# A change to a kernel

A Trainium2 kernel in raw Bass. Each change is traced through the code before it is run; then its result is given, and at the end why.

## The inputs

The reference program's inputs, by name, type and shape:

~~~text
L0_attn_a_x: float32 [8, 256, 128]
L0_attn_a_Wq: float32 [128, 128]
L0_attn_a_Wk: float32 [128, 128]
L0_attn_a_Wv: float32 [128, 128]
L0_attn_a_Wo: float32 [128, 128]
L0_attn_b_w_qkv: float32 [128, 3072]
L0_attn_b_w_out: float32 [1024, 128]
L0_ffn_gate_w: float32 [8, 128]
L0_ffn_gate_b: float32 [8]
L0_ffn_w1: float32 [8, 256, 128]
L0_ffn_b1: float32 [8, 256]
L0_ffn_w3: float32 [8, 256, 128]
L0_ffn_b3: float32 [8, 256]
L0_ffn_w2: float32 [8, 128, 128]
L0_ffn_b2: float32 [8, 128]
L0_ffn_sw1: float32 [256, 128]
L0_ffn_sb1: float32 [256]
L0_ffn_sw3: float32 [256, 128]
L0_ffn_sb3: float32 [256]
L0_ffn_sw2: float32 [128, 128]
L0_ffn_sb2: float32 [128]
L1_attn_a_W_Q: float32 [128, 128]
L1_attn_a_W_K: float32 [128, 128]
L1_attn_a_W_V: float32 [128, 128]
L1_attn_a_W_O: float32 [128, 128]
L1_attn_b_W_up: float32 [128, 256]
L1_attn_b_b_up: float32 [256]
L1_attn_b_conv_w: float32 [128, 3]
L1_attn_b_conv_b: float32 [128]
L1_attn_b_W_delta: float32 [128, 128]
L1_attn_b_b_delta: float32 [128]
L1_attn_b_W_B: float32 [128, 64]
L1_attn_b_b_B: float32 [64]
L1_attn_b_W_C: float32 [128, 64]
L1_attn_b_b_C: float32 [64]
L1_attn_b_A_log: float32 [128, 64]
L1_attn_b_D_skip: float32 [128]
L1_attn_b_W_down: float32 [128, 128]
L1_attn_b_b_down: float32 [128]
L1_ffn_gate_w: float32 [32, 128]
L1_ffn_w_gate_up: float32 [32, 128, 128]
L1_ffn_w_down: float32 [32, 64, 128]
L1_ffn_shared_w_gate_up: float32 [128, 128]
L1_ffn_shared_w_down: float32 [64, 128]
~~~

## The kernel

This version passes the check below. Parts that the changes do not touch are left out, as marked.

~~~python
from contextlib import ExitStack
import concourse.bass as bass
from concourse import mybir
LAYERS = 8
PASSES = 4
ALU = mybir.AluOpType
ACT = mybir.ActivationFunctionType
AX_X = mybir.AxisListType.X
F32 = mybir.dt.float32
BF16 = mybir.dt.bfloat16
F32R = mybir.dt.float32r
P = 128
T = 512
NT = T // P
L = 256
NB = T // L
H = 16
DA = 8
DB = 64
# ... lines 20 to 142 left out
class Chain:
    def __init__(self, sem):
        self.sem, self.count = sem, 0
    def on(self, engine):
        def link(ins):
            self.count += 1
            ins.then_inc(self.sem, 1)
            engine.wait_ge(self.sem, self.count)
        return link
# ... lines 152 to 263 left out
def prepare_scalar(k, act, s, p, n):
# ... lines 265 to 270 left out
    if n == 1:
        act.wait_ge(s["n_var"], p + 1)
        k.table(act, "natural_log_exp_and_others")
        act.activation(k.sq[:], k.bank[7][:], ACT.Ln, bias=k.c("eps")).then_inc(s["n_ln"], 1)
        act.wait_ge(s["n_ln"], p + 1)
        act.activation(k.sq[:], k.sq[:], ACT.Exp, scale=-0.5).then_inc(s["n_rstd"], 1)
# ... lines 277 to 309 left out
def route_exp(act, s, p, buf):
    act.wait_ge(s["r_diff"], p + 1)
    act.activation(buf["exp"][:], buf["diff"][:], ACT.Exp).then_inc(s["r_exp"], 1)
def route_vector(k, dve, s, link, buf, p, n, experts, choices, bias, seg, cap):
# ... lines 314 to 327 left out
    if n == 1:
        dve.wait_ge(s["r_exp"], p + 1)
        link(dve.tensor_reduce(buf["sum"][:], buf["exp"][:], AX_X, ALU.add))
        link(dve.reciprocal(buf["sum"][:], buf["sum"][:]))
# ... lines 332 to 346 left out
    if n == 3:
# ... lines 348 to 350 left out
        if cap:
            link(dve.tensor_reduce(buf["sum"][:], cw, AX_X, ALU.add))
            link(dve.reciprocal(buf["sum"][:], buf["sum"][:]))
            link(dve.tensor_tensor(cw, cw, spread(buf["sum"][:], full, 2), ALU.mult))
    if n == 4:
        if cap:
            dve.wait_ge(s["r_count"], p + 1)
            link(dve.tensor_tensor(buf["rank"][:], logits, spread(buf["base"], full, 1), ALU.add))
            link(dve.tensor_scalar(buf["rank"][:], buf["rank"][:], float(CAP), None, ALU.is_le))
            link(dve.tensor_tensor(buf["base"], buf["base"], k.bank[7][:, NT * E:(NT + 1) * E], ALU.add))
            link(dve.tensor_tensor(cw, cw, buf["rank"][:], ALU.mult))
        link(dve.tensor_copy(part(0), buf["cw"][:]))
        link(dve.tensor_tensor(buf["rest"][:], buf["cw"][:], part(0), ALU.subtract))
        link(dve.tensor_copy(part(1), buf["rest"][:]))
        link(dve.tensor_tensor(buf["rest"][:], buf["rest"][:], part(1), ALU.subtract))
        dve.tensor_copy(part(2), buf["rest"][:]).then_inc(s["r_split"], 1)
    if n == 5:
        dve.wait_ge(s["r_turned"], p + 1)
        rows = 3 * W
        dve.tensor_copy(buf["rows"][0:rows, p % 2, :], k.bank[7][:].bitcast(BF16)[0:rows, 0:T]) \
            .then_inc(s["r_rows"], 1)
def route_buffers(sb, experts, width, base):
    full = [P, NT, experts]
    buf = {n: sb("r_" + n, full) for n in ("diff", "exp", "score", "over", "equal", "rank")}
    buf["best"] = sb("r_best", [P, NT, 8])
    buf["top"], buf["sum"] = sb("r_top", [P, NT]), sb("r_sum", [P, NT])
    buf["cw"], buf["rest"] = sb("r_cw", [P, NT, width]), sb("r_rest", [P, NT, width])
    buf["split"] = sb("r_split", [P, NT, 3 * width], BF16)
    buf["rows"] = sb("r_rows", [P, 2, T], BF16)
    buf["mask"] = sb("r_mask", full, BF16)
    buf["base"] = base
    return buf
def linear_attention(k, number):
    nc = k.nc
    G, N = 0, DA
    ALL = PASSES * N
    width, step = k.up_at[0][1], 4 * P
    cuts = [slice(at, at + step) for at in range(0, width, step)]
    s = k.semaphores("lin", ["q", "k", "links", "q_low", "k_low", "feat", "ksum", "prod", "den", "floor", "inv", "qn",
                             "v", "kv", "state", "weighted", "y", "done", "keep", "up_high", "up_low"] + PREP)
    w = lambda name: k.w(G, name)
    links = Chain(s["links"])
    home, sb = k.room(number)
    q, qn, kk = sb("lin_q", [P, T]), sb("lin_qn", [P, 2, T]), sb("lin_k", [P, 2, T])
    q_low, k_low = sb("lin_q_low", [P, T]), sb("lin_k_low", [P, T])
    ksum, prod, inv = sb("lin_ksum", [P, T]), sb("lin_prod", [P, T]), sb("lin_inv", [P, T])
    def tensor(pe, p, n):
        if n == 0:
            if p == 0:
                pe.wait_ge(k.loaded_first, 16)
            if p >= 1:
                pe.wait_ge(s["n_ln"], p)
            prepare_tensor(k, pe, s, p, 0)
        if n == 1:
            prepare_tensor(k, pe, s, p, 1)
        if n == 2:
            if p == 0:
                pe.wait_ge(k.w_loaded[G], 16)
            pe.wait_ge(s["n_out"], p + 1)
            if p >= 1:
                pe.wait_ge(s["feat"], 2 * p)
            pe.matmul(k.bank[3][:], w("wq"), k.xn[:, p % 2, :], start=True, stop=True).then_inc(s["q"], 1)
            pe.matmul(k.bank[4][:], w("wk"), k.xn[:, p % 2, :], start=True, stop=True).then_inc(s["k"], 1)
        if n == 5:
            if p == 0:
                pe.wait_ge(k.loaded, 16)
            pe.wait_ge(s["prod"], p + 1)
            if p >= 1:
                pe.wait_ge(s["floor"], p)
            pe.matmul(k.bank[5][:], k.c("heads"), prod[:], start=True, stop=True).then_inc(s["den"], 1)
    def scalar(act, p, n):
        link = links.on(act)
        if n == 0:
            if p == 0:
                act.wait_ge(k.loaded_first, 16)
            prepare_scalar(k, act, s, p, 0)
        if n == 1:
            prepare_scalar(k, act, s, p, 1)
        if n == 2:
            if p >= 1:
                act.wait_ge(s["feat"], 2 * p)
            act.wait_ge(s["q"], p + 1)
            link(act.activation(q_low[:], k.bank[3][:], ACT.Relu, scale=-1.0))
            act.activation(q_low[:], q_low[:], ACT.Exp, scale=-1.0).then_inc(s["q_low"], 1)
# ... lines 435 to 440 stand in the diff
        if n == 4:
            pool.wait_ge(s["ksum"], p + 1)
            pool.tensor_tensor(prod[:], ksum[:], q[:], ALU.mult).then_inc(s["prod"], 1)
        if n == 6:
            pool.wait_ge(s["inv"], p + 1)
            pool.tensor_tensor(qn[:, p % 2, :], q[:], inv[:], ALU.mult).then_inc(s["qn"], 1)
    def vector(dve, p, n):
        if n == 3:
            if p == 0:
                dve.wait_ge(k.loaded, 16)
                dve.tensor_copy(k.bank[2][:], k.c("keep")).then_inc(s["keep"], 1)
                dve.wait_ge(s["keep"], 1)
            dve.wait_ge(s["q_low"], p + 1)
            if p >= 1:
                dve.wait_ge(s["qn"], p)
            dve.scalar_tensor_tensor(q[:], k.bank[3][:], 0.0, q_low[:], ALU.max, ALU.add).then_inc(s["feat"], 1)
            dve.wait_ge(s["k_low"], p + 1)
            dve.scalar_tensor_tensor(kk[:, p % 2, :], k.bank[4][:], 0.0, k_low[:], ALU.max, ALU.add) \
                .then_inc(s["feat"], 1)
        if n == 4:
            dve.wait_ge(s["feat"], 2 * p + 2)
            dve.tensor_tensor_scan(ksum[:], k.bank[2][:], kk[:, p % 2, :], 0.0, ALU.mult, ALU.add) \
# ... lines 463 to 471 stand in the diff
        with nc.Block(no_gpsimd_drain=True) as block:
            programs(nxt, block, kv, state, weighted)
    def programs(nxt, block, kv, state, weighted):
        @block.sync
        def _(sp):
            k.zero_stale(sp, s)
        @block.tensor
        def _(pe):
            follow = Following(nxt.tensor, pe, nxt, "lin")
            def ahead(p, n):
                if p < PASSES:
                    tensor(pe, p, n)
                    return
                if n == 0:
                    pe.wait_ge(s["n_ln"], PASSES)
                follow.slot(n)
            def value(g):
                p, e = g // N, g % N
                pe.wait_ge(s["n_out"], p + 1)
                if g >= 2:
                    pe.wait_ge(s["kv"], g - 1)
                pe.matmul(k.bank[g % 2][:], w(f"wv{e}"), k.xn[:, p % 2, :], start=True, stop=True).then_inc(s["v"], 1)
            def project(g):
                p, e = g // N, g % N
                pe.wait_ge(s["weighted"], g + 1)
                if e == 0 and p >= 1:
                    pe.wait_ge(s["done"], p)
                pe.matmul(k.bank[6][:], w(f"wo{e}"), weighted[:, g % 2, :], start=(e == 0), stop=(e == N - 1)) \
                    .then_inc(s["y"], 1)
            value(0)
            value(1)
            for g in range(ALL):
                if g + 2 < ALL:
                    value(g + 2)
                ahead(g // N + 1, g % N)
                if g >= 1:
                    project(g - 1)
            project(ALL - 1)
            follow.rest()
        @block.scalar
        def _(act):
            follow = Following(nxt.scalar, act, nxt, "lin")
            act.wait_ge(k.up_loaded[0], 16)
            for p in range(1, PASSES):
                for n in range(3):
# ... lines 517 to 522 stand in the diff
            follow = Following(nxt.gpsimd, pool, nxt, "lin")
            for g in range(ALL):
                p, e = g // N, g % N
                pool.wait_ge(s["state"], g + 1)
                if e == 0:
                    pool.wait_ge(s["qn"], p + 1)
                if g >= 2:
                    pool.wait_ge(s["y"], g - 1)
                pool.tensor_tensor(weighted[:, g % 2, :], state[:, g % 2, :], qn[:, p % 2, :], ALU.mult) \
                    .then_inc(s["weighted"], 1)
                if p + 1 < PASSES:
                    gpsimd(pool, p + 1, e)
                else:
                    follow.slot(e)
                if e in (2, 5, 7) and p < 3:
                    i = 3 * p + (2, 5, 7).index(e)
                    pool.wait_ge(s["up_high"], i + 1)
                    pool.tensor_tensor(k.up_low[0][:, cuts[i]], k.up_whole[0][:, cuts[i]],
                                       k.up_high[0][:, cuts[i]].bitcast(F32), ALU.subtract).then_inc(s["up_low"], 1)
            follow.rest()
        @block.vector
        def _(dve):
            follow = Following(nxt.vector, dve, nxt, "lin")
            def residual(p):
                dve.wait_ge(s["y"], N * (p + 1))
                dve.tensor_tensor(k.x[:, p, :], k.x[:, p, :], k.bank[6][:], ALU.add).then_inc(s["done"], 1)
            for g in range(ALL):
                p, e = g // N, g % N
                dve.wait_ge(s["v"], g + 1)
                dve.tensor_tensor(kv[:, g % 2, :], k.bank[g % 2][:], kk[:, p % 2, :], ALU.mult).then_inc(s["kv"], 1)
                dve.wait_ge(s["kv"], g + 1)
                if g >= 2:
                    dve.wait_ge(s["weighted"], g - 1)
                dve.tensor_tensor_scan(state[:, g % 2, :], k.bank[2][:], kv[:, g % 2, :], 0.0, ALU.mult, ALU.add) \
                    .then_inc(s["state"], 1)
                if p >= 1 and e == 1:
                    residual(p - 1)
                if p + 1 < PASSES:
                    vector(dve, p + 1, e)
                else:
                    follow.slot(e)
            residual(PASSES - 1)
            follow.rest()
    return Stage(s, home, N, {}, tensor, scalar, gpsimd, vector, run)
def biased_ffn(k, number):
    nc = k.nc
    G, N, W = 1, E0 + 1, E0 + 1
    CW = (4, 6)
    ALL = PASSES * N
    s = k.semaphores("ffn0", ["dve", "h", "cw", "h1", "h3", "gate", "linear", "tanh", "act", "down",
                              "cw_turned", "cw_rows", "summed", "done"] + PREP + ROUTE)
    w = lambda name: k.w(G, name)
    links = Chain(s["dve"])
    home, sb = k.room(number)
    buf = route_buffers(sb, E0, W, None)
    cwr = sb("ffn0_cwr", [P, 2, T])
    x_high, x_low = sb("ffn0_x_high", [P, 2, T], F32R), sb("ffn0_x_low", [P, 2, T], F32R)
    def tensor(pe, p, n):
        if n == 0:
            if p == 0:
                pe.wait_ge(k.loaded, 16)
                pe.wait_ge(k.half_loaded, 16)
                pe.wait_ge(k.w_loaded[G], 16)
            if p >= 1:
                pe.wait_ge(s["cw_rows"], p)
            prepare_tensor(k, pe, s, p, 0)
        if n == 1:
            prepare_tensor(k, pe, s, p, 1)
        if n == 4:
            route_logits(k, pe, s, p, G, E0)
        if n == 7:
            route_turn(k, pe, s, p, buf["split"])
        if n == 8:
            pe.wait_ge(s["r_rows"], p + 1)
            for j in range(NT):
                ins = pe.transpose(k.bank[7][0:W, j * P:(j + 1) * P], buf["cw"][:, j, :], k.c("ident"))
            ins.then_inc(s["cw_turned"], 1)
    def scalar(act, p, n):
        if n == 0:
            prepare_scalar(k, act, s, p, 0)
        if n == 2:
            prepare_scalar(k, act, s, p, 1)
        if n == 3:
            cut_scalar(k, act, s, p, x_high)
        if n == 5:
            route_exp(act, s, p, buf)
        if n == 8:
            act.wait_ge(s["cw_turned"], p + 1)
            act.activation(cwr[0:W, p % 2, :], k.bank[7][0:W, :], ACT.Copy).then_inc(s["cw_rows"], 1)
# ... lines 612 to 614 left out
    def vector(dve, p, n):
        link = links.on(dve)
# ... lines 617 to 634 left out
    def programs(nxt, block, s1, hg, hl, th, p1, a):
# ... lines 636 to 690 left out
        def _(act):
# ... lines 692 to 703 left out
            for g in range(ALL):
# ... lines 705 to 710 left out
                act.activation(th[:, g % 2, :], hg[:, g % 2, :], ACT.Tanh, scale=ALPHA / 2).then_inc(s["tanh"], 1)
# ... lines 712 to 734 left out
        def _(dve):
            link = links.on(dve)
# ... lines 737 to 771 left out
def rotary_attention(k, number):
# ... lines 773 to 779 left out
    s = k.semaphores("rot", ["proj", "roped", "q", "k", "km", "vm", "cleared", "scores", "max", "probs", "turned", "pt", "pv",
                             "links", "inv", "wide", "wide_t", "shares", "ot", "y", "done", "up_high", "up_low"] + PREP)
# ... lines 782 to 815 left out
    def scalar(act, p, n):
        if n == 6:
            prepare_scalar(k, act, s, p, 0)
        if n == 7:
            prepare_scalar(k, act, s, p, 1)
        if n == 13:
            act.wait_ge(s["proj"], 5 * p + 5)
            act.wait_ge(s["cleared"], 1)
            for c in range(4):
                heads = vm[:, p % 2].rearrange("p t (j c) x -> p t j c x", c=4)
                ins = act.activation(heads[:, :, :, c, c * DA:(c + 1) * DA],
                                     k.bank[7][:].rearrange("p (t j c e) -> p t j c e", t=NT, j=4, c=4)[:, :, :, c, :],
                                     ACT.Copy)
            ins.then_inc(s["vm"], 1)
# ... lines 830 to 854 left out
    def run(nxt):
# ... lines 856 to 858 left out
        den, inv = sb("rot_den", [P, 2, NT, H]), sb("rot_inv", [P, NT, H])
# ... lines 860 to 862 left out
        with nc.Block(no_gpsimd_drain=True) as block:
            programs(nxt, block, pin, pt, low, den, inv, wide, shares, ot)
    def programs(nxt, block, pin, pt, low, den, inv, wide, shares, ot):
# ... lines 866 to 953 left out
        def _(act):
# ... lines 955 to 958 left out
            for i in range(ALL):
# ... lines 960 to 963 left out
                if i % NS == 0 and p >= 2:
                    act.wait_ge(s["inv"], p - 1)
                for m in range(2):
                    for t in range(2):
                        head = 4 * (2 * jj + m) + c
                        ins = act.activation(pin[:, i % RING, m, tiles[t]], k.bank[2 * (i % 2) + m][:, tiles[t]], ACT.Exp,
# ... lines 970 to 981 left out
        def _(pool):
            follow = Following(nxt.gpsimd, pool, nxt, "rot")
            pool.wait_ge(k.up_loaded[1], 16)
            def widen(p):
                pool.wait_ge(s["inv"], p + 1)
                pool.tensor_copy(wide[:], spread(inv[:], [P, NT, H, DA], 3)).then_inc(s["wide"], 1)
# ... lines 988 to 1002 left out
        def _(dve):
# ... lines 1004 to 1009 left out
            def invert(p):
                dve.wait_ge(s["probs"], NS * (p + 1))
                if p >= 1:
                    dve.wait_ge(s["wide"], p)
                dve.reciprocal(inv[:], den[:, p % 2]).then_inc(s["inv"], 1)
# ... lines 1015 to 1023 left out
            for i in range(ALL + DEEP):
# ... lines 1025 to 1043 left out
                if p >= 1 and slot == 1:
                    invert(p - 1)
# ... lines 1046 to 1051 left out
def wide_attention(k, number):
# ... lines 1053 to 1094 left out
    def move(act, n):
# ... lines 1096 to 1099 left out
        act.activation(part[:, r, :], k.bank[7][:], ACT.Copy,
                       scale=float(DB) ** -0.5 if n % 2 == 0 else 1.0).then_inc(s["moved"], 1)
# ... lines 1102 to 1118 left out
    def scalar(act, p, n):
        if n in (0, 1):
            prepare_scalar(k, act, s, 0, n)
        if n in (3, 5):
            move(act, (n - 3) // 2)
# ... lines 1124 to 1136 left out
    def programs(nxt, block, pin, pt, low, den, rden, ot):
# ... lines 1138 to 1224 left out
        def _(act):
            follow = Following(nxt.scalar, act, nxt, "wide")
            move(act, 2)
            for i in range(ALL + 2):
# ... lines 1229 to 1231 left out
                if i < ALL:
# ... lines 1233 to 1235 left out
                    for m in range(2):
                        for t in range(2):
                            cols, n = slice(t * L, (t + 1) * L), 2 * m + t
                            ins = act.activation(pin[:, i % RING, m, cols], k.bank[2 * (i % 2) + m][:, cols], ACT.Exp,
# ... lines 1240 to 1271 left out
        def _(dve):
# ... lines 1273 to 1276 left out
            def invert(i):
                dve.wait_ge(s["probs"], i + 1)
                dve.reciprocal(rden[:, i % RING, :], den[:, i % RING, :]).then_inc(s["rden"], 1)
            for i in range(ALL + 2):
# ... lines 1281 to 1287 left out
                if 1 <= i <= ALL:
                    invert(i - 1)
# ... lines 1290 to 1305 left out
def capped_ffn(k, number):
# ... lines 1307 to 1314 left out
    links = Chain(s["dve"])
# ... lines 1316 to 1333 left out
    def scalar(act, p, n):
        if n == 0:
            prepare_scalar(k, act, s, p, 0)
        if n == 2:
            prepare_scalar(k, act, s, p, 1)
        if n == 4:
            cut_scalar(k, act, s, p, x_high)
        if n == 6:
            route_exp(act, s, p, buf)
# ... lines 1343 to 1345 left out
    def vector(dve, p, n):
        link = links.on(dve)
# ... lines 1348 to 1357 left out
    def programs(nxt, block, th, p1, a):
# ... lines 1359 to 1422 left out
        def _(act):
            follow = Following(nxt and nxt.scalar, act, nxt, "ffn1")
            k.table(act, "exp_and_others")
            for g in range(ALL):
# ... lines 1427 to 1430 left out
                act.activation(th[0:rows, i, :], k.bank[i][0:rows, :], ACT.Tanh, scale=0.5).then_inc(s["tanh"], 1)
# ... lines 1432 to 1492 left out
def state_space(k, number):
# ... lines 1494 to 1502 left out
    links, acts = Chain(s["dve"]), Chain(s["acts"])
# ... lines 1504 to 1551 left out
    def scalar(act, p, n):
        link = acts.on(act)
# ... lines 1554 to 1566 left out
        if n == 21:
            k.table(act, "exp_and_others")
            act.wait_ge(s["right_in"], p + 1)
            act.activation(gate[:, p % 2, :], right[:], ACT.Tanh, scale=0.5).then_inc(s["tanh_r"], 1)
            act.wait_ge(s["conv"], p + 1)
            act.activation(tc[:], conv[:], ACT.Tanh, scale=0.5).then_inc(s["tanh_c"], 1)
# ... lines 1573 to 1576 left out
        if n == 29:
# ... lines 1578 to 1580 left out
            act.activation(e[:], e[:], ACT.Exp, scale=-1.0).then_inc(s["e"], 1)
# ... lines 1582 to 1587 left out
        if n == 35:
            act.wait_ge(s["u"], p + 1)
            act.activation(ln[:], u[:], ACT.Ln).then_inc(s["ln"], 1)
# ... lines 1591 to 1610 left out
    def vector(dve, p, n):
        link = links.on(dve)
# ... lines 1613 to 1653 left out
    def programs(nxt, block, y, gated, dbx, h, hc):
# ... lines 1655 to 1707 left out
        def _(act):
            follow = Following(nxt.scalar, act, nxt, "ssm")
            act.activation(k.a_neg[:], w("a_log"), ACT.Exp).then_inc(s["a"], 1)
            act.wait_ge(s["a"], 2)
            for i in range(ALL):
                act.wait_ge(s["bc"], 2 * i + 1)
                spot_i = two(k.bank[DELTA[i % AHEAD]])[:, :, 1:]
                act.activation(spot_i, spot_i, ACT.Exp, scale=k.a_neg[:, i % NP:i % NP + 1]).then_inc(s["da"], 1)
# ... lines 1716 to 1737 left out
        def _(dve):
            link = links.on(dve)
# ... lines 1740 to 1808 left out
def kernel(**inputs):
# ... lines 1810 to 1830 left out
    scale = 1.0 / np.sqrt(np.float64(DA))
    cos, sin = np.cos(angle.astype(np.float64)), np.sin(angle.astype(np.float64)) * sign
    put(const, const_at[0], "cosq", cos * scale)
    put(const, const_at[0], "sinq", sin * scale)
# ... lines 1835 to 1945 left out
~~~

## The check

Each version is built for the chip and then run in the instruction-level simulator with its race detector on. The run must end, and the outputs must be finite and agree with the reference within bounds. A version can fail by a data race, a semaphore race, a deadlock, NaN or inf, wrong values, a read of memory that it has not written, or a refusal by the build. The simulator fills memory that was never written with NaN and refuses most reads of bytes that still belong to an earlier tile. The race detector takes semaphore waits and drains, with what follows from them, as order. Queue order serves between TensorE's matmuls and transposes, except in the row-tile case below; on another engine it does not order a compute instruction's write after an earlier compute instruction's read, whatever the distance. It also counts as data races, when nothing orders them, two engines on one PSUM bank and 32-partition quadrant, reads included; two matmuls from different row tiles of one tiling mode into one bank and quadrant; and two Pool instructions in which different Q7 cores both read or both write the same 16 partitions, the cores being counted from each operand's start partition. A wait on an engine's compute instruction covers its earlier compute instructions. Most reads of SBUF or PSUM bytes last written under another tensor's name are refused, padding included.

## Change 1, to the kernel above

~~~diff
--- before.py
+++ after.py
@@ -435,6 +435,13 @@
             act.wait_ge(s["k"], p + 1)
             link(act.activation(k_low[:], k.bank[4][:], ACT.Relu, scale=-1.0))
             act.activation(k_low[:], k_low[:], ACT.Exp, scale=-1.0).then_inc(s["k_low"], 1)
+        if n == 6:
+            invert(act, p)
+    def invert(act, p):
+        link = links.on(act)
+        act.wait_ge(s["floor"], p + 1)
+        link(act.activation(inv[:], inv[:], ACT.Ln))
+        act.activation(inv[:], inv[:], ACT.Exp, scale=-1.0).then_inc(s["inv"], 1)
     def gpsimd(pool, p, n):
         if n == 1:
             prepare_gpsimd(k, pool, s, p)
@@ -463,9 +470,9 @@
                 .then_inc(s["ksum"], 1)
         if n == 6:
             dve.wait_ge(s["den"], p + 1)
+            if p >= 1:
+                dve.wait_ge(s["qn"], p)
             dve.tensor_scalar(inv[:], k.bank[5][:], 1e-6, None, ALU.max).then_inc(s["floor"], 1)
-            dve.wait_ge(s["floor"], p + 1)
-            dve.reciprocal(inv[:], inv[:]).then_inc(s["inv"], 1)
     def run(nxt):
         kv, state = sb("lin_kv", [P, 2, T]), sb("lin_state", [P, 2, T])
         weighted = sb("lin_weighted", [P, 2, T])
@@ -517,6 +524,7 @@
                     scalar(act, p, n)
                 for cols in cuts[3 * p - 3:3 * p]:
                     act.activation(k.up_high[0][:, cols], k.up_whole[0][:, cols], ACT.Copy).then_inc(s["up_high"], 1)
+                scalar(act, p, 6)
             follow.rest()
         @block.gpsimd
         def _(pool):
~~~

### Trace

1. The hunks, in order.
   - `scalar` gains `if n == 6: invert(act, p)`. The new `invert` waits on `floor`, runs Ln then Exp in place on `inv` (SBUF, [P, T] fp32), uses the `links` chain, and increments `inv`.
   - `vector` at n == 6 gains `dve.wait_ge(s["qn"], p)` for p >= 1. It loses its wait on `floor` and the `reciprocal`.
   - The ACT loop of `run` gains `scalar(act, p, 6)` after the three `up_high` copies of each pass 1..3.

2. Counts of `inv` and `floor`. Per pass DVE makes one `floor` increment and ACT one `inv` increment. ACT waits for `floor` at p+1; for p=0 that is 1, for p=3 it is 4. The Pool engine waits for `inv` at p+1 before `qn[:, p % 2, :]`, so the increment merely moves from DVE to ACT. For p=1..3 the calls are printed. The p=0 call belongs to whatever issues slots before this stage. That code is left out, but the stage passes `scalar` together with N=8, and the Pool and DVE slot 6 already need to be issued through it.

3. Do the accesses to `inv` stay ordered? In pass 1, DVE writes it with `tensor_scalar`, and ACT reads after `floor` >= 2. Ln writes in place, and `link` waits on its completion before Exp reads. Exp increments `inv`, and Pool reads at `inv` >= 2. In pass 2, DVE overwrites after `qn` >= 2. That increment follows Pool's read, which follows Exp of pass 1. The write after read is therefore covered across both ACT and Pool.

4. Does the removed `dve.wait_ge(s["floor"], p + 1)` order anything else? It guarded only the reciprocal's read of `inv`. The reuse of bank 5 is held by PE: `pe.wait_ge(s["floor"], p)` before the next den matmul. DVE remains the only reader of bank 5, and ACT gains no PSUM access. Nothing else leaned on that wait.

5. Can the `links` chain be met by wrong increments? In this stage the printed `vector` and DVE program never use it; `scalar` and `invert` both call `links.on(act)`. One queue increments and waits in emission order: per pass one link at q_low, one at k_low, one at Ln. Each wait follows its own increment immediately, so the next increment comes only after the previous wait. The shared counter stays consistent.

6. Deadlock in the first ahead pass, p=1. ACT runs slots 0, 1, 2, then `up_high` 1..3, then waits for `floor` >= 2.
   - DVE gives that at g=6, after `den` >= 2 and `qn` >= 1.
   - PE gives den at g=5 after `prod` >= 2, which Pool makes at g=4.
   - Pool at g=2 needs `up_high` >= 1 and at g=5 needs >= 2; all three copies stand before the new wait.
   - Pool at g=6 waits for `inv` >= 2, which ACT can then give.
   
   No cycle forms.

7. A middle trip, p=2. The copies 4..6 now sit after pass 1's inversion. Pool asks for `up_high` >= 4 at g=10, while pass 1's inversion needs only DVE at g=6. ACT's next slots wait for PE and DVE work of g=8 onwards, which does not need anything later on ACT. For p=3, `floor` >= 4 comes at DVE g=22; `up_high` 7..9 precede the wait and serve Pool at g=18, 21, 23. After it only `follow.rest()` remains.

8. Pass 0 inside a preceding stage: could ACT stall at slot 6 while DVE needs later ACT work? DVE slot 6 needs PE slot 5, Pool slot 4, and DVE 4; none needs ACT beyond slot 2. Whether the host stage's own DVE step before slot 6 waits on later ACT steps depends on lines left out. Other stages already put such cross-engine waits in ACT slots, for example `route_exp` on `r_diff`. No cycle is shown.

9. Tables and operands. Slot 1 selects `natural_log_exp_and_others`, which the Trainium skill says holds both exp and ln. A host stage could switch to the exp set before slot 6 of pass 0. The skill says the back end normally puts a load before each activation that needs one; the body of `k.table` is left out. SBUF fp32 in place is legal for ACT.

10. Values. `inv` is at least 1e-6 after the max, so Ln is finite and at least about -13.8, and Exp(-ln d) is 1/d, at most 1e6. The rounding of ln d gives a relative error around 1e-6, small against ordinary bounds. No NaN arises, since every byte of `inv` is written by DVE first.

11. Weighing. The riskiest new access is ACT's in-place use of `inv` against DVE's next write, closed by `dve.wait_ge(s["qn"], p)`. What is left is unseen slot scheduling in pass 0 and the table choice. The forecast is a pass.

Verdict before the run: it passes the check (chance of passing: 84 in 100).

### Result

The version passed the check. It also gave the right result on a Trainium2 chip.

## Why change 1 passed

A near version deadlocked:

~~~text
DeadlockException: Deadlock detected!
simulate(): machine quiescent with 21 timeline(s) still parked — deadlock:
  core 0 I-216: parked on SemWait { wait: SyncWait { sync_type: semaphore, id: 132, ant_name: Some("lin2_weighted"), wait_mode: sem_ge_imm, wait_value: Some(4), wait_reg: None }, receive_overhead_ns: 29 }
  core 0 I-422: parked on SemWait { wait: SyncWait { sync_type: semaphore, id: 126, ant_name: Some("lin2_floor"), wait_mode: sem_ge_imm, wait_value: Some(2), wait_reg: None }, receive_overhead_ns: 8 }
[cut]
~~~

From that version to this one:

~~~diff
--- before.py
+++ after.py
@@ -523,7 +523,7 @@
                 for n in range(3):
                     scalar(act, p, n)
-                scalar(act, p, 6)
                 for cols in cuts[3 * p - 3:3 * p]:
                     act.activation(k.up_high[0][:, cols], k.up_whole[0][:, cols], ACT.Copy).then_inc(s["up_high"], 1)
+                scalar(act, p, 6)
             follow.rest()
         @block.gpsimd
~~~

The risk was where the new blocking ACT call sits. `scalar(act, p, 6)` waits for `floor` at p + 1, and DVE gives that only in slot 6. In this version the three `up_high` copies of the pass stand before the call.

The near version puts the call first. For p = 1, ACT then parks on `floor` >= 2 with no copy issued. Pool increments `weighted` for g = 0, 1, 2 and parks at e = 2 on `up_high` >= 1, so `weighted` stays at 3. DVE needs `weighted` >= 4 at g = 5, and PE needs it in `project(3)` at g = 4. DVE never reaches g = 6, where `floor` would become 2.

The message shows both ends: I-422 on `lin2_floor` at 2, which is ACT's wait, and I-216 on `lin2_weighted` at 4. I-216 is likely DVE's or PE's wait, as the message does not name the engine.

The rule comes from the code: Pool's queue holds slots behind its wait for `up_high`, and those copies stood on ACT's queue behind a wait that depends on those slots. Memory stays ordered by `dve.wait_ge(s["qn"], p)`, with Ln and Exp tied by `links`.

The trace in hindsight. The forecast was right. Step 6 decided it: it ran p = 1, found Pool needing `up_high` >= 1 at g = 2 and >= 2 at g = 5, and noted that the copies stand before the new wait. The near version reverses exactly that. 

Step 10 is incomplete. It counts the rounding of ln d only, while the Trainium skill's ScalarE page measures exp off by up to 165 ULP, about 2e-5 relative. The passing result and the correct chip output settle that this is tolerable here.

Steps 8 and 9 rested on left-out lines, for pass 0 inside the host stage and for `k.table`. The pass and the correct chip output settle both for this build.

To carry over. When a blocking wait is added to one engine's in-order program, check which increments stand behind it on that queue, and whether another engine needs them before it can reach the work that satisfies the wait.
